# A change to a kernel

A Trainium2 kernel in Tile. Each change is traced through the code before it is run; then its result is given, and at the end why.

## The inputs

From the reference program:

~~~python
kernel_name = 'mk_adj_resnorm_d4_adj_64_2a66e1'
~~~

The reference program's inputs, by name, type and shape:

~~~text
x: float32 [8, 2048, 64]
adj: int32 [2048, 2048]
L0_gnn_W: float32 [64, 64]
L0_gnn_a: float32 [128, 1]
L0_gnn_node_weights: float32 [2048]
L0_gnn_node_bias: float32 [2048]
L0_gnn_ln_gamma: float32 [64]
L0_gnn_ln_beta: float32 [64]
L1_gnn_W: float32 [64, 64]
L1_gnn_a: float32 [128, 1]
L2_gnn_W: float32 [64, 64]
L2_gnn_a: float32 [128, 1]
L3_gnn_w0: float32 [1, 1]
L3_gnn_b0: float32 [1]
L3_gnn_wa: float32 [64]
L3_gnn_ba: float32 [64]
~~~

## The kernel

This version passes the check below. Parts that the changes do not touch are left out, as marked.

~~~python
from contextlib import ExitStack
import concourse.bass as bass
import concourse.tile as tile
from concourse import mybir
from concourse.masks import make_identity
from concourse._compat import with_exitstack
F32 = mybir.dt.float32
BF16 = mybir.dt.bfloat16
U8 = mybir.dt.uint8
FP8 = mybir.dt.float8e4
I32 = mybir.dt.int32
AF = mybir.ActivationFunctionType
ALU = mybir.AluOpType
AX = mybir.AxisListType
P = 128
# ... lines 16 to 32 left out
def gnn4_kernel(ctx: ExitStack, tc: tile.TileContext, t, out):
    nc = tc.nc
    x_in, adjT = t["x"], t["adjT"]
    B, N, F = x_in.shape
    K = N // P
    K2 = K // 2
    F1 = F + 1
    NCH = N // 512
# ... lines 41 to 47 stand in the diff
    psE = ctx.enter_context(tc.tile_pool(name="psE", bufs=5, space=PSUM))
    pl = ctx.enter_context(tc.tile_pool(name="pl", bufs=1, space=PSUM))
    pm = ctx.enter_context(tc.tile_pool(name="pm", bufs=2, space=PSUM))
# ... lines 51 to 60 left out
    class Slots:
        def __init__(self, n):
            self.n = n
            self.queue = []
        def take(self, n=1):
            me = object()
            self.queue.append(me)
            while self.n < n or self.queue[0] is not me:
                yield 1
            self.queue.pop(0)
            self.n -= n
# ... lines 72 to 80 stand in the diff
    def bc_f(v, n=K, f=F):
        return v[:, :, None].to_broadcast([P, n, f])
    def bc_k(v, n=K, f=F):
        return v[:, None, :].to_broadcast([P, n, f])
    ident = consts.tile([P, P], F32, name="ident")
    make_identity(nc, ident)
# ... lines 87 to 90 left out
    class Rows:
        def __init__(self, tile_, unit):
            self.t = tile_
            self.unit = unit
            self.v = tile_[:, : K * F].rearrange("p (k f) -> p k f", k=K)
            if unit:
                self.parts = [
                    (slice(0, F - 1), self.v[:, :, 1:]),
                    (slice(F - 1, F), tile_[:, K * F + 1 :, None]),
                ]
            else:
                self.parts = [(slice(0, F), self.v)]
        def block(self, k):
            o = k * F + self.unit
            return self.t[:, o : o + F]
        def settle(self):
            if self.unit:
                pool.tensor_copy(self.parts[1][1], self.t[:, F : K * F + 1 : F, None])
                pool.memset(self.v[:, :, 0:1], 1.0)
    def rows_tile(pool, tag, name, unit=True):
        return Rows(pool.tile([P, K * F1 + 1], F32, tag=tag, name=name), unit)
    x_cur = {}
    def load_x(b):
        x = rows_tile(xpool, "x", f"x_{b}", False)
        nc.sync.dma_start(x.v, x_in[b].rearrange("(k p) f -> p k f", p=P))
        x_cur[b] = x
    load_x(0)
    work = ctx.enter_context(tc.tile_pool(name="work", bufs=2))
    early_ = ExitStack()
    early = early_.enter_context(tc.tile_pool(name="early", bufs=3))
    def dram_row(name, eng=nc.sync):
        v = consts.tile([P, F], F32, name=name + "_bc")
        src = t[name]
        eng.dma_start(v, bass.AP(tensor=src.tensor, offset=src.offset, ap=[[0, P], [1, F]]))
        return v
    nodes_r = early.tile([2 * K, P], F32, tag="rt", name="nodes_r", bufs=1)
    nc.scalar.dma_start(nodes_r[:K], t["L0_gnn_node_weights"].rearrange("(k p) -> k p", p=P))
    nc.scalar.dma_start(nodes_r[K:], t["L0_gnn_node_bias"].rearrange("(k p) -> k p", p=P))
    w0 = early.tile([P, F], F32, tag="w0", name="w0", bufs=1)
    for h in range(2):
        nc.scalar.dma_start(w0[h * F : (h + 1) * F], t["L0_gnn_W"])
    a0 = early.tile([P, 2, F], F32, tag="a0", name="a0", bufs=1)
    src = t["L0_gnn_a"]
    nc.scalar.dma_start(
        a0, bass.AP(tensor=src.tensor, offset=src.offset, ap=[[0, P], [F, 2], [1, F]])
    )
    gamma = dram_row("L0_gnn_ln_gamma")
    beta = dram_row("L0_gnn_ln_beta")
    nodes = consts.tile([P, 2 * K], F32, name="nodes")
    p = psum("p_nodes")
    pe.transpose(p[:, : 2 * K], nodes_r, ident[: 2 * K, : 2 * K])
# ... lines 142 to 144 left out
    wm = early.tile([P, 1], F32, tag="wm", name="wm", bufs=1)
    dve.tensor_reduce(wm, w0, AX.X, ALU.add)
    dve.tensor_scalar(wm, wm, 1.0 / F, None, ALU.mult)
    w0s = early.tile([P, F2], F32, tag="w0s", name="w0s", bufs=1)
    dve.tensor_scalar(w0s[:, :F], w0, wm, None, ALU.subtract)
    ga = early.tile([P, 2, F], F32, tag="ga", name="ga", bufs=1)
# ... lines 151 to 153 left out
    dve.tensor_reduce(w0s[:, F:], ga, AX.X, ALU.add)
# ... lines 155 to 159 left out
    dve.tensor_reduce(s_off, ga, AX.X, ALU.add)
# ... lines 161 to 164 left out
    zeros_h = consts.tile([P, 2 * K], BF16, name="zeros_h")
    nc.gpsimd.memset(zeros_h, 0.0)
    emptyT = consts.tile([P, 512], BF16, name="emptyT")
# ... lines 168 to 176 stand in the diff
        elif jb < K:
            raws[jb] = []
            for h in range(2):
                r = early.tile([P, N // 2], I32, tag="raw", name=f"raw_{jb}_{h}", bufs=4)
                nc.sync.dma_start(
                    r, adjT[jb * P : (jb + 1) * P, h * (N // 2) : (h + 1) * (N // 2)]
                )
                raws[jb].append(r)
    def mask(p, jb):
        for h in range(2):
            dve.tensor_scalar(
# ... lines 188 to 194 stand in the diff
        if jb >= K - 3:
            load_x(jb - K + 6)
        if jb == 0:
# ... lines 198 to 208 left out
    def empties(p):
# ... lines 210 to 215 left out
        em = tmp.tile([P, 4, NCH, 32], F32, tag="oT", name="em")
        dve.tensor_copy(
            em,
            empty.rearrange("p (c k) -> p k c", k=4)[:, :, :, None].to_broadcast([P, 4, NCH, 32]),
        )
        q = psE.tile([P, 512], F32, tag="e", name="p_empty")
        for k in range(4):
            pe.transpose(
# ... lines 224 to 233 stand in the diff
    nc.gpsimd.memset(lse_up, LSE_UP)
# ... lines 235 to 241 stand in the diff
        nc.gpsimd.memset(later[32 * c : 32 * c + 1, 0:1], 0.0)
        nc.gpsimd.memset(later[32 * c : 32 * c + 2, 1:2], 0.0)
    s_top = consts.tile([P, 2, B], F32, name="s_top")
    beyond = consts.tile([P, 1], F32, name="beyond")
    ext = consts.tile([P, 2], F32, name="ext")
    nc.gpsimd.memset(ext[:, 0:1], X_MAX)
    nc.gpsimd.memset(ext[:, 1:2], -X_MAX)
# ... lines 249 to 257 stand in the diff
    rs_w, last_w, a_cols = [], [], [None]
    for layer in range(3):
        rs = early.tile([P, F1], F32, tag="rs_w", name=f"rs_{layer}")
        last = early.tile([P, F], F32, tag="last", name=f"last_{layer}")
        rs_w.append(rs)
        last_w.append(last)
        nc.gpsimd.memset(rs, 0.0)
# ... lines 265 to 293 stand in the diff
            rr = early.tile([P, F1], F32, tag="rr", name=f"rr_{layer}", bufs=2)
            dve.memset(rr, 0.0)
            dve.tensor_tensor(rr[:, :F], rs[:, :F], last, ALU.subtract)
# ... lines 297 to 310 left out
            RH.append(rh)
            if layer == 0:
                AS.append(None)
                continue
            yield from pm_slots.take()
            p = psum(f"p_rt_{layer}")
            pe.transpose(p[:F, :P], rr[:, :F], ident)
            yield 1
            rt = early.tile([F, P], F32, tag="rt", name=f"rt_{layer}", bufs=1)
            dve.tensor_copy(rt, p[:F, :P])
            pm_slots.give()
            yield from pm_slots.take()
            p = psum(f"p_as_{layer}")
            pe.matmul(p[:, :2], lhsT=rt, rhs=a_cols[layer], start=True, stop=True)
# ... lines 325 to 330 left out
            pm_slots.give()
            AS.append(as_)
        dve.tensor_tensor(ident2, ident[:, :F], ident[:, F:], ALU.add)
        dve.tensor_scalar(l3c[:, 0:1], l3c[:, 0:1], INV_SQRT2, None, ALU.mult)
        yield 1
        yield from softplus(fext, small.tile([P, 2], F32, tag="sp", name="sp_ext", bufs=1), ext)
        dve.tensor_scalar(l3off, wa, fext[:, 0:1], None, ALU.mult)
        dve.scalar_tensor_tensor(l3off, wa, fext[:, 1:2], l3off, ALU.mult, ALU.max)
        dve.tensor_scalar(l3off, l3off, -1.0, HEADROOM, ALU.mult, ALU.add)
        yield 1
        dve.tensor_reduce(beyond, wa, AX.X, ALU.max, apply_absolute_value=True)
# ... lines 342 to 346 left out
    def inv_std(st, n, name, centered=False):
        s1, s2 = st[:, 0], st[:, 1]
# ... lines 349 to 352 left out
        else:
            dve.scalar_tensor_tensor(q, s1, 1.0 / (F * F), s1, ALU.mult, ALU.mult)
# ... lines 355 to 357 left out
        yield 3 if now[0] < 2 else 2
        if not centered:
            dve.scalar_tensor_tensor(s1, s1, -1.0 / F, s2, ALU.mult, ALU.mult)
    def stats(y, n, name):
        st = small.tile([P, 2, n], F32, tag="st", name=f"st_{name}", bufs=4)
        yield from sq_slots.take()
        sq = tmp.tile([P, n, F], F32, tag="sq", name=f"sq_{name}")
        act.activation(sq, y, AF.Square)
        dve.tensor_reduce(st[:, 0], y, AX.X, ALU.add)
        yield 1
        dve.tensor_reduce(st[:, 1], sq, AX.X, ALU.add)
        sq_slots.give()
        yield from inv_std(st, n, name)
        return st[:, 0], st[:, 1]
    def transposed(xT, sums, src, name):
        ps = []
        yield from pm_slots.take(2)
        for g in range(2):
            p = psum(f"p_xT_{name}_{g}")
            for k in range(4):
                q = 4 * g + k
                pe.transpose(p[:, k * P : (k + 1) * P], src[:, 2 * q : 2 * q + 2, :], ident)
            ps.append(p)
# ... lines 381 to 388 left out
        pm_slots.give(2)
        yield 1
    V = {}
    class Scores:
        pass
    S = {}
    def exponentials(sc, s1, s2, s, layer, b, n):
# ... lines 396 to 408 stand in the diff
        pm_slots.give()
        a = sc.mean = small.tile([P, F], BF16, tag="mean3", name=f"mean3_{n}", bufs=B + 1)
# ... lines 411 to 416 left out
        sc.whole = True
    def rows_term(sc, p, n):
        rT = small.tile([K, P], F32, tag="rT", name=f"rT_{n}")
        act.copy(rT, p)
        sc.row = dram.tile([K, P], F32, tag="row_d", name=f"row_d_{n}", bufs=B + 1)
        nc.sync.dma_start(sc.row, rT)
    def features0(b):
        n = f"0_{b}"
        x = x_cur[b].v
        xs = early.tile([P, K, F], F32, tag="xs", name=f"xs_{b}", bufs=1)
        for k in range(K):
# ... lines 428 to 434 left out
            if k == K2 - 1:
                yield 1
        yield 1
        yield from xT_slots.take()
# ... lines 439 to 444 stand in the diff
            yield from pm_slots.take(2)
            for g in (2 * half, 2 * half + 1):
# ... lines 447 to 455 left out
                ps.append((g, p))
# ... lines 457 to 461 left out
            pm_slots.give(2)
        xT_slots.give()
        yield from sq_slots.take()
# ... lines 465 to 468 left out
        dve.tensor_reduce(st[:, 1], sq, AX.X, ALU.add)
        sq_slots.give()
        yield from inv_std(st, K, f"h_{b}", centered=True)
        rs = st[:, 1]
        sc = S[0, b] = Scores()
        s = small.tile([P, 2, K], F32, tag="s0", name=f"s_{n}")
        dve.tensor_tensor(
# ... lines 476 to 482 stand in the diff
        yield 1
        rows_term(sc, p[:K, :P], n)
        pm_slots.give()
        y = rows_tile(early, "y", f"y_{b}")
        for k in range(K2):
            act.activation(y.block(k), h[:, k, :F], AF.Copy, scale=rs[:, k : k + 1])
        yield 1
        for k in range(K2, K):
            act.activation(y.block(k), h[:, k, :F], AF.Copy, scale=rs[:, k : k + 1])
        y.settle()
        V[0, b] = y
        src = y.v
        for m in (8, 4, 2, 1):
            pool.tensor_tensor(h[:, :m, :F], src[:, :m], src[:, m : 2 * m], ALU.add)
            src = h[:, :, :F]
        yield 4
# ... lines 499 to 504 stand in the diff
        n = f"{layer}_{b}"
        sc = S[layer, b] = Scores()
        yield from xT_slots.take()
        xT = tmp.tile([P, K2, P], F32, tag="xT", name=f"xTv_{n}")
        sums = small.tile([P, 2], F32, tag="sums", name=f"sumsv_{n}", bufs=4)
        yield from transposed(xT, sums, V[layer, b].v, f"{n}v")
        yield from pm_slots.take()
        p = psum(f"p_s_{n}")
        for q in range(K2):
# ... lines 514 to 516 left out
        s = p[:, : 4 * K2].rearrange("p (q r w) -> p w q r", r=2, w=2)
# ... lines 518 to 525 left out
        xT_slots.give()
        yield 2
        if layer == 2:
            g = groups2[b // NB]
            if b % NB == 0:
                g.s = small.tile([P, 2, NB, K], F32, tag="s", name=f"s_{n}")
            act.copy(g.s[:, :, b % NB].rearrange("p w (q r) -> p w q r", r=2), s)
            bg.add(mean_pieces(sc, p[:, 64 : 64 + F], n), begun=True)
# ... lines 534 to 545 stand in the diff
        return (layer, b) in V and hasattr(S.get((layer, b)), "row")
    def prepare(layer, b):
        n = f"{layer}_{b}"
        sc = S[layer, b]
        sc.r = work.tile([P, N], F32, tag="row", name=f"row_{n}")
        nc.sync.dma_start(
            sc.r, bass.AP(tensor=sc.row.tensor, offset=sc.row.offset, ap=[[0, P], [1, N]])
        )
        if layer < 2:
            sc.v = work.tile([P, K, F], F32, tag="pv", name=f"pv_{n}", bufs=2)
            pool.tensor_tensor(sc.v, V[layer, b].v, bc_f(sc.e[:, 2]), ALU.mult)
        else:
            sc.v = V[layer, b].v
    class Group:
        pass
    groups2 = [Group() for _ in range(B // NB)]
    def group(gi):
        bs = list(range(gi * NB, (gi + 1) * NB))
        g = groups2[gi]
        nm = f"g{gi}"
        s = g.s
        lc = small.tile([P, 2, NB], F32, tag="lc", name=f"lc_{nm}")
        dve.tensor_reduce(lc[:, 0], s[:, 1], AX.X, ALU.max)
        dve.tensor_reduce(lc[:, 1], s[:, 1], AX.X, ALU.min, negate=True)
        yield from pm_slots.take()
        p = psum(f"p_lc_{nm}")
        pe.transpose(p[: 2 * NB, :P], lc.rearrange("p a b -> p (a b)"), ident)
        yield 1
        lt = small.tile([2 * NB, 1], F32, tag="lt", name=f"lt_{nm}")
        dve.tensor_reduce(lt, p[: 2 * NB, :P], AX.X, ALU.max)
        pm_slots.give()
        yield 1
        yield from pm_slots.take()
        p = psum(f"p_lim_{nm}")
        pe.matmul(
            p[:, : 2 * NB],
            lhsT=lt.to_broadcast([2 * NB, P]),
            rhs=ident[: 2 * NB, : 2 * NB],
# ... lines 584 to 587 left out
        lim = small.tile([P, 2, NB], F32, tag="lim", name=f"lim_{nm}")
        dve.tensor_copy(lim, p[:, : 2 * NB].rearrange("p (a b) -> p a b", a=2))
        pm_slots.give()
        sc = small.tile([P, 4, NB], F32, tag="sc", name=f"sc_{nm}")
        dve.tensor_tensor(sc[:, 3], lim[:, 0], lim[:, 1], ALU.add)
        far = small.tile([P, 2], F32, tag="far", name=f"far_{nm}")
        dve.tensor_reduce(far[:, 0:1], sc[:, 3], AX.X, ALU.max)
        dve.tensor_scalar(far[:, 0:1], far[:, 0:1], -S2_SPAN, None, ALU.add)
        dve.tensor_tensor(beyond, beyond, far[:, 0:1], ALU.max)
        dve.tensor_scalar(sc[:, 0], sc[:, 3], SPAN, 1.0 / SPAN, ALU.max, ALU.mult)
        dve.reciprocal(sc[:, 1], sc[:, 0])
        dve.tensor_scalar(sc[:, 2], sc[:, 3], ALPHA, -80.0, ALU.mult, ALU.add)
        dve.tensor_scalar(sc[:, 2], sc[:, 2], 0.0, 40.0, ALU.max, ALU.min)
        dve.scalar_tensor_tensor(
            sc[:, 3], lim[:, 0], 1.0 - ALPHA, sc[:, 2], ALU.mult, ALU.add
        )
        yield 1
        g.s2 = small.tile([P, NB, K], F32, tag="s2", name=f"s2_{nm}")
        dve.tensor_tensor(g.s2, s[:, 1], bc_f(lim[:, 0], NB, K), ALU.subtract)
        tt = small.tile([P, NB, K], F32, tag="tt", name=f"tt_{nm}")
        dve.tensor_tensor(tt, g.s2, bc_f(sc[:, 1], NB, K), ALU.mult)
# ... lines 609 to 611 left out
        g.hi = small.tile([P, NB, K], F32, tag="hi", name=f"hi_{nm}")
# ... lines 613 to 622 left out
        p = pl.tile([P, 4 * F], F32, tag="pl", name=f"p_lse_{nm}")
# ... lines 624 to 642 left out
        pl_slots.give()
        dve.tensor_tensor(am, am, bc_k(half_ldeg, NB, K), ALU.subtract)
        dve.tensor_tensor(am, am, bc_f(sc[:, 0], NB, K), ALU.mult)
        dve.tensor_scalar(am, am, -1.0, TOP, ALU.mult, ALU.add)
        dve.scalar_tensor_tensor(
            tt, s[:, 0], 1.0 - ALPHA, bc_f(sc[:, 3], NB, K), ALU.mult, ALU.add
# ... lines 649 to 651 left out
        yield from pm_slots.take()
        p = psum(f"p_am_{nm}")
        pe.transpose(p[: NB * K, :P], am.rearrange("p b k -> p (b k)"), ident)
        amT = small.tile([NB * K, P], F32, tag="amT", name=f"amT_{nm}", bufs=1)
        yield 1
        act.copy(amT, p[: NB * K, :P])
        pm_slots.give()
        rows_d = dram.tile([NB * K, P], F32, tag="rows_d", name=f"rows_d_{nm}")
        nc.sync.dma_start(rows_d, amT)
        for i, b in enumerate(bs):
            S[2, b].row = rows_d[i * K : (i + 1) * K, :]
# ... lines 663 to 665 left out
    def unit(layer, b):
        u = Unit()
        u.layer, u.b, u.n = layer, b, f"{layer}_{b}"
        u.s = S[layer, b]
        u.acc = [psE.tile([P, 512], F32, tag="e", name=f"acc_{u.n}_{c}") for c in range(2)]
        return u
    ahead = {}
    def clamp(layer, b, jb):
        s = S[layer, b]
        i, g = b % NB, groups2[b // NB]
        w = work.tile([P, N], F32, tag="w", name=f"w_{layer}_{b}_{jb}", bufs=4)
# ... lines 677 to 679 left out
        ahead[b, jb] = w
    def exponential(b, chunk):
        jb, c = divmod(chunk, NCH)
        i, g = b % NB, groups2[b // NB]
        e = psE.tile([P, 512], F32, tag="e", name=f"e_{b}_{jb}_{c}")
        act.activation(
            e, ahead[b, jb][:, c * 512 : (c + 1) * 512], AF.Exp, bias=g.s2[:, i, jb : jb + 1]
        )
        ahead[b, jb, c] = e
    def attend(u, jb):
        s = u.s
        if u.layer < 2:
            w = work.tile([P, N], F32, tag="w", name=f"w_{u.n}_{jb}", bufs=4)
# ... lines 693 to 695 left out
        else:
            w = ahead[u.b, jb]
            if jb + 2 < K:
                clamp(u.layer, u.b, jb + 2)
# ... lines 700 to 707 stand in the diff
                sums[c],
                lhsT=s.v[:, jb, :],
                rhs=w[:, c * 512 : (c + 1) * 512],
# ... lines 711 to 713 left out
        if jb == K - 1:
            assert s.whole
            for c in range(NCH):
                rows = slice(32 * c, 32 * c + 3)
                pe.matmul(sums[c], lhsT=s.mean[rows], rhs=emptyT[rows], start=False, stop=True)
    def finish(u):
        layer, b = u.layer, u.b
        yield from o_slots.take()
# ... lines 722 to 724 left out
        if layer == 0:
            hb = early.tile([P, K, F], F32, tag="hb", name=f"hb_{u.n}", bufs=1)
            for sl, y in V[0, b].parts:
# ... lines 728 to 733 left out
        for c in range(2):
            ps = []
            yield from pm_slots.take(2)
            for s0 in (0, 2):
                p = psum(f"p_o_{u.n}_{c}_{s0}")
                for s in range(2):
                    k = s0 + s
                    pe.matmul(
                        p[:, s * 2 * F1 : (s + 1) * 2 * F1],
                        lhsT=oT[:, c, k * P : (k + 1) * P],
                        rhs=RH[layer].rearrange("p h f -> p (h f)"),
                        start=True,
# ... lines 746 to 752 stand in the diff
                dve.reciprocal(den, p4[:, :, :, F])
                if layer == 2:
                    dve.tensor_tensor(
# ... lines 756 to 760 left out
                    continue
# ... lines 762 to 769 left out
            pm_slots.give(2)
        if layer == 2:
            for sl, x in x_cur[b].parts:
                dve.scalar_tensor_tensor(o[:, :, sl], o[:, :, sl], 0.0, x, ALU.max, ALU.add)
            yield 1
        else:
# ... lines 776 to 779 left out
            yield from e_slots.take()
# ... lines 781 to 783 left out
            yield 1
            for sl, x in x_cur[b].parts:
# ... lines 786 to 796 stand in the diff
            yield 1
        else:
            yield 1
            for k in range(K):
                act.activation(
                    xn.block(k), o[:, k], AF.Identity, scale=rs[:, k : k + 1], bias=nm[:, k : k + 1]
                )
                if k % K2 == K2 - 1:
                    yield 1
            xn.settle()
        o_slots.give()
        x_cur[b] = xn
        V[layer + 1, b] = xn
# ... lines 810 to 812 left out
    pairs = []
    now = [0]
    def l3_features(b):
        if b % 2 == 0:
            q = Pair()
            q.bs, q.n, q.fm, q.ready = [b, b + 1], f"{b}", {}, 0
            pairs.append(q)
        else:
            q = pairs[-1]
        i = b % 2
# ... lines 823 to 834 stand in the diff
        dve.tensor_reduce(fs, f.rearrange("p k f -> p f k"), AX.X, ALU.add)
        yield 3
# ... lines 837 to 849 stand in the diff
        yield from pm_slots.take()
        p = psum(f"p_fm_{n}")
        pe.matmul(p[:, :F], lhsT=ones, rhs=fs, start=True, stop=True)
# ... lines 853 to 855 left out
        pm_slots.give()
        act.copy(q.v[1][:, :, i], v)
        yield 1
        pool.tensor_tensor(q.v[2][:, :, i], v, q.v[1][:, :, i], ALU.subtract)
# ... lines 860 to 866 stand in the diff
                yield 1
# ... lines 868 to 873 stand in the diff
                alone = now[0] == 3
                if alone:
                    p = psE.tile([P, 512], F32, tag="e", name=f"p_l3_{q.n}_{ib}")[:, : 4 * F]
                else:
                    yield from pl_slots.take()
                    p = pl.tile([P, 4 * F], F32, tag="pl", name=f"p_l3_{q.n}_{ib}")
                for jb in range(K):
                    for v in q.v:
                        pe.matmul(
# ... lines 883 to 885 left out
                            start=(jb == 0 and v is q.v[0]),
                            stop=(jb == K - 1 and v is q.v[2]),
                        )
                    if jb % K2 == K2 - 1:
                        yield 1 if m else 2
                act.activation(
                    q.nd[:, ib % K4],
# ... lines 893 to 895 left out
                )
                if not alone:
# ... lines 898 to 904 stand in the diff
        num, den = nd[:, :, :, 0], nd[:, :, :, 1]
        yield from e_slots.take()
        e = tmp.tile([P, K4, 2, F], F32, tag="e", name=f"e_{n}")
        for i, b in enumerate(q.bs):
            pool.tensor_tensor(e[:, :, i], bc_f(empty[:, ks], K4), bc_k(q.fm[i], K4), ALU.mult)
            pool.tensor_tensor(e[:, :, i], e[:, :, i], x_cur[b].v[:, ks], ALU.add)
        yield 1
        dve.reciprocal(den, den)
        yield 1
# ... lines 914 to 926 stand in the diff
                o[:, :, i],
            )
        xT_slots.give()
    class Streams:
        def __init__(self):
            self.all = []
        def add(self, gen, begun=False):
            self.all.append([gen, next(gen) if begun else 0])
        def step(self):
            for st in list(self.all):
                if st[1] > 0:
                    st[1] -= 1
                    continue
                try:
                    st[1] = next(st[0]) - 1
                except StopIteration:
                    self.all.remove(st)
        def run(self):
            while self.all:
# ... lines 946 to 953 left out
    todo += [(0, b) for b in range(4, B)] + [(2, 0), (2, 1)]
    todo += [(1, b) for b in range(4, B)] + [(2, b) for b in range(2, B)]
    bg = Streams()
    late = None
# ... lines 958 to 974 stand in the diff
        for layer in range(2):
            dve.tensor_scalar(s_top[:, layer], s_top[:, layer], -S_MAX[layer], None, ALU.add)
        top = small.tile([P, 2], F32, tag="top", name="top")
        dve.tensor_reduce(top[:, 0:1], s_top, AX.XY, ALU.max)
        yield 1
        yield from pm_slots.take()
        p = psum("p_top")
        pe.transpose(p[:1, :P], top[:, 0:1], ident)
        yield 1
        dve.tensor_reduce(top[0:1, 1:2], p[:1, :P], AX.X, ALU.max)
        pm_slots.give()
        dve.tensor_tensor(beyond[0:1, :], beyond[0:1, :], top[0:1, 1:2], ALU.max)
        dve.tensor_scalar(flag, beyond[0:1, :], 0.0, None, ALU.is_gt)
    for n, (layer, b) in enumerate(todo):
        if (layer, b) == (2, 1):
            early_.close()
            late = ctx.enter_context(tc.tile_pool(name="late", bufs=1))
            bg.add(l3_products())
        if (layer, b) == (2, 5):
            bg.add(flags())
        u = unit(layer, b)
# ... lines 996 to 1010 stand in the diff
                else:
                    end += [1, lambda b=b: l3_features(b)]
                if layer == 1 and b % NB == NB - 1:
                    end += [lambda b=b: group(b // NB)]
                bg.add(chain(*end), begun=True)
            elif not done and jb >= 10 and ready(*nxt):
                prepare(*nxt)
                done = True
            if done and nxt is not None and nxt[0] == 2 and jb >= K - 2:
                clamp(*nxt, jb - (K - 2))
            if layer == 0 and jb == 2 and 6 <= b + 4 < B:
                load_x(b + 4)
            if layer == 0 and jb == 6 and 2 <= b + 2 < B:
                bg.add(features0(b + 2))
            bg.step()
        while not done:
            bg.step()
            if ready(*nxt):
                prepare(*nxt)
                done = True
# ... lines 1031 to 1039 stand in the diff
@with_exitstack
def general_kernel(ctx: ExitStack, tc: tile.TileContext, t, out):
    nc = tc.nc
    x_in, adj = t["x"], t["adj"]
    B, N, F = x_in.shape
    K = N // P
    K2 = K // 2
    NCH = N // 512
    PSUM = bass.MemoryType.PSUM
    consts = ctx.enter_context(tc.tile_pool(name="consts", bufs=1))
    xpool = ctx.enter_context(tc.tile_pool(name="xpool", bufs=B + 1))
    small = ctx.enter_context(tc.tile_pool(name="small", bufs=2))
    tmp = ctx.enter_context(tc.tile_pool(name="tmp", bufs=1))
    ps = ctx.enter_context(tc.tile_pool(name="ps", bufs=4, space=PSUM))
    pacc = ctx.enter_context(tc.tile_pool(name="pacc", bufs=4, space=PSUM))
    def psum(name):
        return ps.tile([P, 512], F32, tag="ps", name=name)
    ident = consts.tile([P, P], F32, name="ident")
    make_identity(nc, ident)
    ident_h = consts.tile([P, P], BF16, name="ident_h")
    nc.vector.tensor_copy(ident_h, ident)
    ident2 = consts.tile([P, F], F32, name="ident2")
    nc.vector.tensor_add(ident2, ident[:, :F], ident[:, F:])
# ... lines 1063 to 1066 left out
    x_cur = {}
    def load_x(b):
        x = xpool.tile([P, K, F], F32, tag="x", name=f"x_{b}")
        nc.sync.dma_start(x, x_in[b].rearrange("(k p) f -> p k f", p=P))
        x_cur[b] = x
    load_x(0)
    W2, a_bc = [], []
    for layer in range(3):
        w = consts.tile([P, P], F32, name=f"w2_{layer}")
        nc.gpsimd.memset(w, 0.0)
        src = t[f"L{layer}_gnn_W"]
        nc.scalar.dma_start(w[:F, :F], src)
        nc.scalar.dma_start(w[F:, F:], src)
        W2.append(w)
        a = consts.tile([P, 2, F], F32, name=f"a_{layer}")
        src = t[f"L{layer}_gnn_a"]
        nc.scalar.dma_start(
            a, bass.AP(tensor=src.tensor, offset=src.offset, ap=[[0, P], [F, 2], [1, F]])
        )
        a_bc.append(a)
    def row_to_all(name):
        v = consts.tile([P, F], F32, name=name + "_bc")
        src = t[name]
        nc.scalar.dma_start(v, bass.AP(tensor=src.tensor, offset=src.offset, ap=[[0, P], [1, F]]))
# ... lines 1091 to 1098 left out
    nc.tensor.transpose(p[:, : 2 * K], nodes_r, ident[: 2 * K, : 2 * K])
    nc.vector.tensor_copy(nodes, p[:, : 2 * K])
    l3c = consts.tile([P, 4], F32, name="l3c")
    w0, b0 = t["L3_gnn_w0"], t["L3_gnn_b0"]
    nc.scalar.dma_start(l3c[:, 0:1], bass.AP(tensor=w0.tensor, offset=w0.offset, ap=[[0, P], [1, 1]]))
    nc.scalar.dma_start(l3c[:, 1:2], bass.AP(tensor=b0.tensor, offset=b0.offset, ap=[[0, P], [1, 1]]))
    for half in range(2):
        rows = slice(half * F, (half + 1) * F)
        for col, name in ((2, "L3_gnn_wa"), (3, "L3_gnn_ba")):
# ... lines 1108 to 1116 left out
    masks = gat.enter_context(tc.tile_pool(name="masks", bufs=1))
    edge = masks.tile([P, K, N], U8, name="edge")
    with tc.tile_pool(name="load", bufs=2) as load:
# ... lines 1120 to 1142 left out
    def bc_f(v, n=K):
        return v[:, :, None].to_broadcast([P, n, F])
    def bc_k(v, n=K):
        return v[:, None, :].to_broadcast([P, n, F])
    def normalize(dst, y, n, name):
# ... lines 1148 to 1155 left out
        rs = small.tile([P, K], F32, tag="rs", name=f"rs_{name}")
# ... lines 1157 to 1159 left out
    rows = gat.enter_context(tc.tile_pool(name="rows", bufs=2))
    work = gat.enter_context(tc.tile_pool(name="work", bufs=2))
# ... lines 1162 to 1183 left out
    def features(layer, b):
        u = Unit()
        u.layer, u.b, u.n = layer, b, f"{layer}_{b}"
# ... lines 1187 to 1221 left out
        u.s1, u.s2 = s[:, 0, :], s[:, 1, :]
# ... lines 1223 to 1241 left out
        u.top = small.tile([P, K], F32, tag="top", name=f"top_{u.n}")
# ... lines 1243 to 1304 left out
    def finish(u):
# ... lines 1306 to 1337 left out
        xn = xpool.tile([P, K, F], F32, tag="x", name=f"xn_{u.n}")
        normalize(xn, o, K, f"x_{u.n}")
        x_cur[u.b] = xn
# ... lines 1341 to 1345 left out
    for i in range(len(todo)):
        nxt = features(*todo[i + 1]) if i + 1 < len(todo) else None
# ... lines 1348 to 1357 left out
    V, fmean = {}, {}
    for b in range(B):
        y = l3.tile([P, K2, P], F32, tag="fa", name=f"f_{b}")
        r = l3.tile([P, K2, P], F32, tag="fb", name=f"r_{b}", bufs=1)
        def post(g, p, y=y, r=r):
            src = p.rearrange("p (k q) -> p k q", k=4)
# ... lines 1364 to 1391 left out
        v = l3.tile([P, K, 2, F], F32, tag="V", name=f"V_{b}", bufs=B)
        V[b] = v
        for i, src in ((0, y), (1, r)):
# ... lines 1395 to 1406 left out
        for jb in range(K):
# ... lines 1408 to 1489 left out
~~~

## The check

Each version is built for the chip and then run in the instruction-level simulator with its race detector on. The run must end, and the outputs must be finite and agree with the reference within bounds. A version can fail by a data race, a semaphore race, a deadlock, NaN or inf, wrong values, a read of memory that it has not written, or a refusal by the build. The simulator fills memory that was never written with NaN and refuses most reads of bytes that still belong to an earlier tile. Tile gives a tile its slot at its first write; tiles of one tag take their slots in the order in which the code first writes them, while other ready work may be reordered; a deadlock over slots is found when the kernel is built.

## Change 1, to the kernel above

~~~diff
--- before.py
+++ after.py
@@ -41,7 +41,7 @@
     NB = 4
     PSUM = bass.MemoryType.PSUM
     consts = ctx.enter_context(tc.tile_pool(name="consts", bufs=1))
-    xpool = ctx.enter_context(tc.tile_pool(name="xpool", bufs=B + 1))
+    xpool = ctx.enter_context(tc.tile_pool(name="xpool", bufs=B))
     small = ctx.enter_context(tc.tile_pool(name="small", bufs=2))
     tmp = ctx.enter_context(tc.tile_pool(name="tmp", bufs=1))
     dram = ctx.enter_context(tc.tile_pool(name="dram", bufs=2, space=bass.MemoryType.DRAM))
@@ -72,9 +72,10 @@
         def give(self, n=1):
             self.n += n
     pm_slots = Slots(2)
-    xT_slots, sq_slots, e_slots, o_slots, v_slots, vf_slots, pl_slots = (
+    xT_slots, h_slots, sq_slots, e_slots, o_slots, v_slots, pl_slots = (
         Slots(1) for _ in range(7)
     )
+    vf_slots, nd_slots = Slots(2), Slots(2)
     pe, dve, act, pool = (InOrder(e) for e in (nc.tensor, nc.vector, nc.scalar, nc.gpsimd))
     def psum(name):
         return pm.tile([P, 512], F32, tag="pm", name=name)
@@ -168,9 +169,9 @@
     empty = consts.tile([P, K], F32, name="empty")
     half_ldeg = consts.tile([P, K], F32, name="half_ldeg")
     raws = {}
-    FIRST = 4
+    AT_W = (0, 1, 2, 3, 6, 7, 8, 9)
     def load_raw(jb):
-        if jb < FIRST:
+        if jb in AT_W:
             r = work.tile([P, N], I32, tag="w", name=f"raw_{jb}", bufs=4)
             nc.sync.dma_start(r, adjT[jb * P : (jb + 1) * P])
             raws[jb] = [r[:, : N // 2], r[:, N // 2 :]]
@@ -188,7 +189,9 @@
                 edge[:, jb, h * (N // 2) : (h + 1) * (N // 2)],
                 raws[jb][h], 0.0, None, ALU.is_gt, saturate=False,
             )
-        if jb >= FIRST:
+        if jb < 6:
+            load_raw(jb + 6)
+        elif jb >= 10:
             load_raw(jb + 2)
         if jb == K2:
             load_x(2)
@@ -224,10 +227,10 @@
                 q[:, k * P : (k + 1) * P], em[:, k].rearrange("p c b -> p (c b)"), ident
             )
         dve.tensor_copy(emptyT, q)
-    for jb in range(FIRST):
+    for jb in range(4):
         load_raw(jb)
     load_x(1)
-    for jb in range(FIRST, FIRST + 2):
+    for jb in range(4, 6):
         load_raw(jb)
     ident2 = consts.tile([P, F], F32, name="ident2")
     lse_up = consts.tile([P, 1], F32, name="lse_up")
@@ -235,7 +238,7 @@
     RH, AS = [], []
     l3c = consts.tile([P, 2], F32, name="l3c")
     l3off = consts.tile([P, F], F32, name="l3off")
-    wa = dram_row("L3_gnn_wa")
+    wa = consts.tile([P, F], F32, name="wa_bc")
     later = consts.tile([P, 2], F32, name="later")
     nc.gpsimd.memset(later, -1.0)
     for c in range(NCH):
@@ -249,9 +252,11 @@
     fext = consts.tile([P, 2], F32, name="fext")
     def softplus(f, y, src):
         act.activation(y, src, AF.Abs, scale=l3c[:, 0:1], bias=l3c[:, 1:2])
+        yield 1
         act.activation(y, y, AF.Exp, scale=-1.0)
         yield 1
         act.activation(y, y, AF.Ln, bias=1.0)
+        yield 1
         act.activation(f, src, AF.Relu, scale=l3c[:, 0:1], bias=l3c[:, 1:2])
         yield 1
         dve.tensor_tensor(f, f, y, ALU.add)
@@ -265,29 +270,36 @@
         if layer == 0:
             nc.gpsimd.memset(last, 0.0)
             nc.gpsimd.memset(last[:, F - 1 : F], 1.0)
-            for h in range(2):
-                nc.sync.dma_start(rs[h * F : h * F + 1, :F], ident[F - 1 : F, :F])
-                nc.sync.dma_start(rs[h * F + 1 : (h + 1) * F, :F], ident[: F - 1, :F])
-            continue
-        src = t[f"L{layer}_gnn_W"]
+        else:
+            a_cols.append(
+                early.tile([F, 2], F32, tag="a_col", name=f"a_col_{layer}", bufs=2)
+            )
+    def load_constants(layer):
+        rs = rs_w[layer]
+        src = t[f"L{layer}_gnn_W"] if layer else ident
         for h in range(2):
-            nc.sync.dma_start(rs[h * F : h * F + 1, :F], src[F - 1 : F, :])
-            nc.sync.dma_start(rs[h * F + 1 : (h + 1) * F, :F], src[: F - 1, :])
+            nc.sync.dma_start(rs[h * F : h * F + 1, :F], src[F - 1 : F, :F])
+            nc.sync.dma_start(rs[h * F + 1 : (h + 1) * F, :F], src[: F - 1, :F])
+        if layer == 0:
+            return
         nc.sync.dma_start(
-            last,
+            last_w[layer],
             bass.AP(tensor=src.tensor, offset=src.offset + (F - 1) * F, ap=[[0, P], [1, F]]),
         )
-        a_col = early.tile([F, 2], F32, tag="a_col", name=f"a_col_{layer}", bufs=2)
         src = t[f"L{layer}_gnn_a"]
         nc.sync.dma_start(
-            a_col, bass.AP(tensor=src.tensor, offset=src.offset, ap=[[1, F], [F, 2]])
-        )
-        a_cols.append(a_col)
-    for i, name in ((0, "L3_gnn_w0"), (1, "L3_gnn_b0")):
-        src = t[name]
-        nc.sync.dma_start(
-            l3c[:, i : i + 1], bass.AP(tensor=src.tensor, offset=src.offset, ap=[[0, P], [1, 1]])
-        )
+            a_cols[layer], bass.AP(tensor=src.tensor, offset=src.offset, ap=[[1, F], [F, 2]])
+        )
+        if layer == 1:
+            return
+        for i, name in ((0, "L3_gnn_w0"), (1, "L3_gnn_b0")):
+            src = t[name]
+            nc.sync.dma_start(
+                l3c[:, i : i + 1],
+                bass.AP(tensor=src.tensor, offset=src.offset, ap=[[0, P], [1, 1]]),
+            )
+        src = t["L3_gnn_wa"]
+        nc.sync.dma_start(wa, bass.AP(tensor=src.tensor, offset=src.offset, ap=[[0, P], [1, F]]))
     def constants():
         for layer in range(3):
             rs, last = rs_w[layer], last_w[layer]
@@ -396,13 +408,15 @@
         sc.e = small.tile([P, 3, K], F32, tag="se", name=f"se_{n}", bufs=B + 1)
         for i, v, scale in ((0, s1, 1.0 - ALPHA), (1, s2, ALPHA - 1.0), (2, s2, 1.0)):
             act.activation(sc.e[:, i], v, AF.Exp, scale=scale)
-        dve.tensor_reduce(
-            s_top[:, layer, b : b + 1],
-            s,
-            AX.XY,
-            ALU.max,
-            apply_absolute_value=True,
-        )
+        def top():
+            dve.tensor_reduce(
+                s_top[:, layer, b : b + 1],
+                s,
+                AX.XY,
+                ALU.max,
+                apply_absolute_value=True,
+            )
+        return top
     def mean_pieces(sc, total, n):
         m = small.tile([P, F], F32, tag="mean", name=f"mean_{n}", bufs=3)
         act.activation(m, total, AF.Copy, scale=1.0 / N)
@@ -439,6 +453,7 @@
         xT = tmp.tile([P, K2, P], F32, tag="xT", name=f"xT_{b}")
         sums = small.tile([P, 2], F32, tag="sums", name=f"sums_{b}", bufs=4)
         yield from transposed(xT, sums, xs, n)
+        yield from h_slots.take()
         h = tmp.tile([P, K, F2], F32, tag="h", name=f"h_{b}")
         for half in range(2):
             ps = []
@@ -476,7 +491,7 @@
             s, h[:, :, F:].rearrange("p k w -> p w k"), bc_k(rs, 2, K), ALU.mult
         )
         dve.tensor_tensor(s, s, bc_f(s_off, 2, K), ALU.add)
-        exponentials(sc, s[:, 0], s[:, 1], s, 0, b, n)
+        exponentials(sc, s[:, 0], s[:, 1], s, 0, b, n)()
         yield from pm_slots.take()
         p = psum(f"p_r_{n}")
         pe.transpose(p[:K, :P], sc.e[:, 0], ident)
@@ -499,6 +514,7 @@
         yield from pm_slots.take()
         p = psum(f"p_mean_{n}")
         pe.matmul(p[:, :F], lhsT=ones, rhs=h[:, 0, :F], start=True, stop=True)
+        h_slots.give()
         yield 1
         yield from mean_pieces(sc, p[:, :F], n)
     def scores(layer, b):
@@ -534,12 +550,13 @@
         else:
             s1 = small.tile([P, 2, K], F32, tag="s0", name=f"s_{n}")
             act.copy(s1.rearrange("p w (q r) -> p w q r", r=2), s)
-            exponentials(sc, s1[:, 0], s1[:, 1], s1, layer, b, n)
+            top = exponentials(sc, s1[:, 0], s1[:, 1], s1, layer, b, n)
             bg.add(mean_pieces(sc, p[:, 64 : 64 + F], n), begun=True)
             yield from pm_slots.take()
             p = psum(f"p_r_{n}")
             pe.transpose(p[:K, :P], sc.e[:, 0], ident)
             yield 1
+            top()
             rows_term(sc, p[:K, :P], n)
             pm_slots.give()
     def ready(layer, b):
@@ -700,8 +717,11 @@
             for c in range(NCH):
                 sl = slice(c * 512, (c + 1) * 512)
                 dve.tensor_tensor(w[:, sl], ahead[u.b, jb, c], edge[:, jb, sl], ALU.mult)
-                if NCH * jb + c + 3 < NCH * K:
-                    exponential(u.b, NCH * jb + c + 3)
+                chunk = NCH * jb + c + 3
+                if chunk < NCH * K:
+                    exponential(u.b, chunk)
+                elif (u.b + 1, 0) in ahead:
+                    exponential(u.b + 1, chunk - NCH * K)
         sums = [u.acc[c // 2][F * (c % 2) : F * (c % 2) + F, :] for c in range(NCH)]
         for c in range(NCH):
             pe.matmul(
@@ -746,7 +766,7 @@
                         stop=True,
                     )
                 ps.append((s0, p))
-            yield 1
+            yield 2 if pairs else 1
             for s0, p in ps:
                 p4 = p[:, : 4 * F1].rearrange("p (s h f) -> p s h f", s=2, h=2)
                 den = small.tile([P, 2, 2], F32, tag="den", name=f"den_{u.n}_{c}_{s0}")
@@ -786,11 +806,11 @@
                 pool.tensor_tensor(
                     e[:, :, sl], e[:, :, sl], x, ALU.add
                 )
-            yield 2
+            yield 2 if layer else 3
             dve.scalar_tensor_tensor(o, o, 0.0, e, ALU.max, ALU.add)
             e_slots.give()
         nm, rs = yield from stats(o, K, f"x_{u.n}")
-        xn = rows_tile(xpool, "x", f"xn_{u.n}", layer < 2)
+        xn = Rows(x_cur[b].t, layer < 2)
         if layer == 2:
             dve.tensor_tensor(o, o, bc_f(rs), ALU.mult)
             dve.tensor_tensor(xn.v, o, bc_f(nm), ALU.add)
@@ -823,12 +843,13 @@
         n = f"3_{b}"
         yield from vf_slots.take()
         yield from e_slots.take()
+        yield from h_slots.take()
         f = tmp.tile([P, K, F], F32, tag="h", name=f"f_{n}")
         y = tmp.tile([P, K, F], F32, tag="e", name=f"sp_{n}")
         yield from softplus(f, y, x_cur[b].v)
         e_slots.give()
         yield 1
-        v = late.tile([P, K, 2, F], F32, tag="vf", name=f"vf_{n}")
+        v = late.tile([P, K, 2, F], F32, tag="vf", name=f"vf_{n}", bufs=2)
         pool.tensor_tensor(v[:, :, 1], f, bc_k(wa), ALU.mult)
         pool.tensor_tensor(v[:, :, 1], v[:, :, 1], bc_k(l3off), ALU.add)
         fs = small.tile([P, F], F32, tag="fs", name=f"fs_{n}")
@@ -837,13 +858,25 @@
         act.activation(v[:, :, 1], v[:, :, 1], AF.Exp)
         yield 1
         dve.tensor_tensor(v[:, :, 0], f, v[:, :, 1], ALU.mult)
+        h_slots.give()
         yield 1
         if i == 0:
-            yield from v_slots.take()
-            q.v = [
-                late.tile([P, K, 2, 2, F], BF16, tag=f"v{m}", name=f"v{m}_{q.n}")
-                for m in range(3)
-            ]
+            if b == B - 2:
+                while now[0] < 3:
+                    yield 1
+                q.v = [
+                    work.tile([P, K, 2, 2, F], BF16, tag="w", name=f"v{m}_{q.n}", bufs=4)
+                    for m in range(3)
+                ]
+            else:
+                yield from v_slots.take()
+                q.v = [
+                    late.tile([P, K, 2, 2, F], BF16, tag=f"v{m}", name=f"v{m}_{q.n}")
+                    for m in range(3)
+                ]
+        else:
+            while not hasattr(q, "v"):
+                yield 1
         act.copy(q.v[0][:, :, i], v)
         yield 1
         pool.tensor_tensor(v, v, q.v[0][:, :, i], ALU.subtract)
@@ -860,7 +893,7 @@
         vf_slots.give()
         yield 1
         q.ready += 1
-    K4 = K // 4
+    K4 = K // 8
     def l3_products():
         for m in range(B // 2):
             while len(pairs) <= m or pairs[m].ready < 2:
@@ -868,6 +901,7 @@
             q = pairs[m]
             for ib in range(K):
                 if ib % K4 == 0:
+                    yield from nd_slots.take()
                     q.nd = late.tile(
                         [P, K4, 2, 2, F], F32, tag="nd", name=f"nd_{q.n}_{ib}", bufs=2
                     )
@@ -898,7 +932,8 @@
                     pl_slots.give()
                 if ib % K4 == K4 - 1:
                     bg.add(l3_finish(q, ib // K4, q.nd))
-            v_slots.give()
+            if m < B // 2 - 1:
+                v_slots.give()
     def l3_finish(q, r, nd):
         ks = slice(r * K4, (r + 1) * K4)
         n = f"3_{q.n}_{r}"
@@ -914,13 +949,14 @@
         yield from xT_slots.take()
         o = tmp.tile([P, K4, 2, F], F32, tag="xT", name=f"o_{n}")
         pool.tensor_tensor(o, num, den, ALU.mult)
+        nd_slots.give()
         pool.tensor_tensor(o, o, e, ALU.add)
         e_slots.give()
         yield 1
         rows = o.rearrange("p k b f -> p (k b) f")
-        nm, rs = yield from stats(rows, K2, n)
-        pool.tensor_tensor(rows, rows, bc_f(rs, K2), ALU.mult)
-        pool.tensor_tensor(rows, rows, bc_f(nm, K2), ALU.add)
+        nm, rs = yield from stats(rows, 2 * K4, n)
+        pool.tensor_tensor(rows, rows, bc_f(rs, 2 * K4), ALU.mult)
+        pool.tensor_tensor(rows, rows, bc_f(nm, 2 * K4), ALU.add)
         for i, b in enumerate(q.bs):
             nc.sync.dma_start(
                 out[b, r * K4 * P : (r + 1) * K4 * P].rearrange("(k p) f -> p k f", p=P),
@@ -958,17 +994,23 @@
     p_deg = psE.tile([P, 512], F32, tag="e", name="p_deg")
     masks = 0
     first = features0(0)
-    plan = {1: 1, 3: 1, 4: 1, 6: 1, 9: 1, 11: 2, 12: 1}
+    plan = {1: 1, 2: 1, 3: 1, 4: 1, 7: 2, 8: 2, 9: 1}
     for i, _ in enumerate(first):
         for _ in range(plan.get(i, 0)):
             mask(p_deg, masks)
             masks += 1
+            if masks == 4:
+                load_constants(0)
+                load_constants(1)
         if i == 6:
             bg.add(features0(1))
         if i > 6:
             bg.step()
-        if (0, 0) in V and "row" in S[0, 0].__dict__ and "r" not in S[0, 0].__dict__:
-            prepare(0, 0)
+        if ready(0, 0):
+            break
+    prepare(0, 0)
+    load_constants(2)
+    bg.all.append([first, 0])
     bg.add(constants())
     flag = consts.tile([1, 1], I32, name="flag")
     def flags():
@@ -996,15 +1038,21 @@
         now[0] = layer
         nxt = todo[n + 1] if n + 1 < len(todo) else None
         done = nxt is None
+        def first_exponentials():
+            for chunk in range(3):
+                if nxt is not None and nxt[0] == 2 and (nxt[1], 0) in ahead:
+                    if (nxt[1], 0, chunk) not in ahead:
+                        exponential(nxt[1], chunk)
         for jb in range(K):
             if n == 0:
-                while masks < min(K, 8 + jb):
+                while masks < min(K, 9 + jb):
                     mask(p_deg, masks)
                     masks += 1
                     if masks == K:
                         empties(p_deg)
             attend(u, jb)
             if jb == K - 1:
+                first_exponentials()
                 end = [lambda u=u: finish(u)]
                 if layer < 2:
                     end += [2 if now[0] < 2 else 1, lambda layer=layer, b=b: scores(layer + 1, b)]
@@ -1031,9 +1079,7 @@
                 if nxt[0] == 2:
                     clamp(*nxt, 0)
                     clamp(*nxt, 1)
-        if nxt is not None and nxt[0] == 2:
-            for chunk in range(3):
-                exponential(nxt[1], chunk)
+        first_exponentials()
     now[0] = 3
     bg.run()
     return nc.values_load(flag, min_val=0, max_val=1)
~~~

### Trace

1. Hunks in order.
 - `xpool` bufs B+1 to B.
 - New counters `h_slots` and `nd_slots` = 2; `vf_slots` goes from 1 to 2.
 - Adjacency blocks 0-3 and 6-9 stage in `work` tag "w", the rest in `early` tag "raw".
 - Constant DMAs move into `load_constants(layer)`, `wa` included. `softplus` gets two more yields.
 - `exponentials` returns `top`. `features0` takes and gives `h_slots`.
 - Layer 2 chunks of the next batch start inside `attend`.
 - Yields change in `finish`, and `xn` is built on `x_cur[b].t`.
 - `l3_features`: "vf" bufs 2, and the last pair's `q.v` goes in "w".
 - `K4` = K//8, `nd_slots` added, last `v_slots.give` skipped, stats over 2*K4.
 - Startup plan, `break`, `load_constants(2)`, `first` moved to `bg`, `first_exponentials`.

2. Sizes. `for m in (8, 4, 2, 1)` halves K, so K = 16, N = 2048, NCH = 4, K2 = 8. With F = 64, F1 = 65. The code and `NB = 4` fit B = 8.

3. Is each x slot enough with B buffers? `load_x` runs for 0, 1, 2 (mask 8), 3, 4, 5 (masks 13-15: jb-K+6), then 6 and 7 from `6 <= b + 4 < B`. That is 8 first writes for 8 slots. No later tile is taken from `xpool`, since `xn = Rows(x_cur[b].t, layer < 2)` allocates nothing.

4. Does the in-place `xn` destroy bytes still needed? The tile is `[P, K * F1 + 1]` = 1041 floats even for a plain load. Unit blocks write k*64+1 to k*64+64, at most index 1024. `settle` copies 64, 128, ..., 1024 to 1025-1040, then writes 1.0 at k*64. In bounds. Old x is read in `for sl, x in x_cur[b].parts`, before `stats` and before the first `xn` write. V[1,b] is read by `scores` and `prepare`, both before `attend`. V[2,b] is the `lhsT` of `attend`, emitted before `finish(2,b)`. Layer 3 reads the final `x_cur[b]`, not overwritten again. The same tile object carries all accesses, so the write-after-read waits are generated.

5. Adjacency loads. Start: 0-3 in "w", 4 and 5 in "raw" (two halves each, 4 slots). Mask 0 issues 6, mask 3 issues 9, masks 4 and 5 issue 10 and 11, masks 6-9 issue nothing, masks 10-13 issue 12-15. Every block 0-15 is loaded once and before its mask. Each load takes a slot whose mask is already emitted.

6. Can `attend` of unit (0,0) wait on an unread raw? `while masks < min(K, 9 + jb)`: at jb = 0 masks 0-8 are out, at jb = 1 mask 9 is. The w tile of jb = 0 needs raw 6, jb = 3 needs raw 9; all are masked earlier. Does not hang.

7. Who writes `rs`, `last`, `a_cols`, `l3c`, `wa` before `constants()`? At masks == 4, reached by plan entries 1-4, layers 0 and 1 load. Could `break` come first? `ready` needs V[0,0], set after the transposes, halves, statistics and `p_r` yields, so well past i = 4. `load_constants(2)` precedes `bg.add(constants())`. `a_cols` has index 0 = None, then layers 1 and 2. `ident[F-1:F, :F]` is the same row as before. Memsets of `rs` precede the DMAs in the code.

8. After `break`, is `first` lost? The name still holds the generator and `bg.all.append([first, 0])` resumes it at `yield 4`. Remaining: `p_mean`, `h_slots.give()`, `mean_pieces`. `assert s.whole` comes at jb = 15, after fifteen steps; it needs one pm slot from a FIFO. `features0(1)` may hold xT and wait for h, but `first` needs only pm. No cycle.

9. Counters elsewhere. `l3_features` takes vf, e, h and gives e after `softplus`, h before any wait for `q.v`. `finish` holds o while waiting for e; the e holder can wait only for h, whose holder moves by itself. `l3_finish` holds nd, then e, then xT; `scores` holding xT needs only pm. nd is given after the last read, `o = num*den`. `l3_products` waits for nd holding no pl slot.

10. v counters: takes by b = 0, 2, 4; gives after m = 0, 1, 2. b = 6 waits for `now[0] == 3`, holding one vf; b = 7 holds the other and waits on `hasattr(q, "v")`. Does the main loop need them? `ready(*nxt)` depends on `features0`, `finish`, `scores` and `group`, none of which takes a v or vf slot, so the loop ends, `now[0] = 3` is set and `bg.run()` releases them.

11. Last `q.v` in "w": 16*2*2*64 bf16 = 8192 bytes, equal to a w tile of 2048 floats. Three of four slots; all `attend` readers are emitted by then.

12. Space. Against the former late phase: vf +8192; nd was 2*4096, now 2*2048, so -4096; one x tile of 4164 bytes less. Net is 68 bytes less before padding, and padding can only enlarge the x saving. Early loses a whole x tile and gains nothing.

13. Chunks. In `attend` jb = 15, c = 1, 2, 3 give chunk 64, 65, 66, hence next 0, 1, 2, only if `(u.b + 1, 0) in ahead`; that w was clamped after jb = 14. Each e tile is allocated after one is consumed: 2 accumulators + 3 chunks = 5 = `bufs=5`. For (2,1) to (1,4) key (2,0) is absent; for b = 7 key (8,0) is absent. `first_exponentials` skips chunks already present, and runs again after the late clamps. From layer 0 or 1 to layer 2, two accumulators plus three chunks also fit. The bias inputs g.s2 precede the row that `ready` needs.

14. Delayed `top()` reads s1, tag "s0", bufs 2. Is it overtaken? Two more s0 tiles would have to be written in a pm take and one step; each `scores` sits behind a `finish` under `o_slots`. That looks unreachable. `s_top` is read by `flags` from (2,5), long after scores(1,7).

15. `l3_finish`: r = 0..7, ks two blocks, rows (k b) = 4 = 2*K4, output rows r*256 to r*256+255. Eight pieces cover 2048. `h` reuse by `f`: given after the DVE product reading f; in `features0` after the `p_mean` matmul. Lines between the f sum and the exp are partly unprinted.

16. Forecast: no printed line leads to a fault. The riskiest new access is the in-place `xn`, closed by the x reads placed before `stats`; the tightest is space, closed by the x tile saved. Hidden lines of `finish` leave some risk over slots.

Verdict before the run: it passes the check (chance of passing: 82 in 100).

### Result

The version passed the check.

## Why change 1 passed

A near version deadlocked:

~~~text
DeadlockException: Deadlock detected!
Tile nd_2_10_9389 (needed by I-9495, InstActivation from kernel.py::57) is waiting for a slot of tag 'nd' of pool 'late' (bufs=2); all of that tag's slots are held by nd_2_6_8968, nd_2_8_9172.
Tile p_l3_2_11_9496 (needed by I-9497, InstMatmult from kernel.py::57) is waiting for a slot of tag 'pl' of pool 'pl' (bufs=1); all of that tag's slots are held by p_l3_2_10_9390.
If the tiles on a line above must be live at the same time, raise bufs= for their tag or give some of them another tag.
  line 1528, in kernel: with _tile.TileContext(nc) as tc:
~~~

From that version to this one:

~~~diff
--- before.py
+++ after.py
@@ -76,5 +76,5 @@
         Slots(1) for _ in range(7)
     )
-    vf_slots = Slots(2)
+    vf_slots, nd_slots = Slots(2), Slots(2)
     pe, dve, act, pool = (InOrder(e) for e in (nc.tensor, nc.vector, nc.scalar, nc.gpsimd))
     def psum(name):
@@ -902,4 +902,5 @@
             for ib in range(K):
                 if ib % K4 == 0:
+                    yield from nd_slots.take()
                     q.nd = late.tile(
                         [P, K4, 2, 2, F], F32, tag="nd", name=f"nd_{q.n}_{ib}", bufs=2
@@ -949,4 +950,5 @@
         o = tmp.tile([P, K4, 2, F], F32, tag="xT", name=f"o_{n}")
         pool.tensor_tensor(o, num, den, ALU.mult)
+        nd_slots.give()
         pool.tensor_tensor(o, o, e, ALU.add)
         e_slots.give()
~~~

The easy place to break is the halved `K4 = K // 8`: `l3_products` now starts an "nd" tile every two blocks, and only two slots exist. Each slot is freed by `pool.tensor_tensor(o, num, den, ALU.mult)` in `l3_finish`, which is emitted only after that generator gets `e_slots` and `xT_slots`. `yield from nd_slots.take()` with `Slots(2)`, paired with `nd_slots.give()` after that multiply, stops the code from emitting a third tile's activation before an older tile's last reader is emitted.

The near version has `K4 = K // 8` and the multiply but neither the `nd_slots` take nor its give, and was refused at build. `nd_2_10` waited while `nd_2_6` and `nd_2_8` held both slots. Its first writer, an `InstActivation`, could not start, so `p_l3_2_10` stayed unread and `p_l3_2_11` could not get the one "pl" slot.

Likely, since the message does not name it, older finish work sat behind that activation or the matmul in the `InOrder` streams: `stats` uses `act.activation(sq, y, AF.Square)` and holders of shared counters use the same engines. The counted wait is a Python yield, so background generators go on emitting. The rule, tiles of one tag take slots in code order and the third needs an emitted, reachable release, comes from the build's check and the message.

On a chip. No chip run of this version is shown, and a pass in the simulator leaves that open.

The trace in hindsight. The forecast was right. Step 9 decided it, with "nd is given after the last read" and "`l3_products` waits for nd holding no pl slot", though it saw no special risk there and step 16 ranked in-place `xn` first.

Step 9 is false in "whose holder moves by itself": in `features0` the h holder waits for `pm_slots.take(2)` and `sq_slots.take()`. It is also false in "the e holder can wait only for h": `l3_finish` holds e while it waits in `xT_slots.take()`, as the step's own next sentence says. Step 15 is false in "partly unprinted": `fs`, the reduce, `yield 3` and the Exp are all printed. Step 14 is a guess that leaves out `features0`, which also allocates tag "s0". Step 16's doubt about hidden `finish` lines is settled for the build and simulator by the pass.

To carry over. When a change cuts work into smaller pieces whose tiles share a fixed `bufs`, check that the generator that writes a tile cannot emit beyond that count before the other generator has emitted the last read of the oldest one.
